# A change to a kernel

A Trainium2 kernel in raw Bass. Each change is traced through the code before it is run; then its result is given, and at the end why.

## The inputs

From the reference program:

~~~python
kernel_name = 'mk_cond_seq_d2_seqx_r4_9a159a'
~~~

The reference program's inputs, by name, type and shape:

~~~text
x: float32 [64, 64, 256]
cond_1024: float32 [64, 256]
mask_BxS_bf0: bool [64, 64]
L0_cond_Wqkv: float32 [256, 768]
L0_cond_Wproj: float32 [256, 256]
L0_cond_bproj: float32 [256]
L0_cond_W1: float32 [256, 1024]
L0_cond_b1: float32 [1024]
L0_cond_W2: float32 [1024, 256]
L0_cond_b2: float32 [256]
L0_cond_g1: float32 [256]
L0_cond_be1: float32 [256]
L0_cond_g2: float32 [256]
L0_cond_be2: float32 [256]
L0_cond_Wada: float32 [256, 1536]
L0_cond_bada: float32 [1536]
L1_cond_w_adaln1: float32 [512, 256]
L1_cond_b_adaln1: float32 [512]
L1_cond_w_adaln2: float32 [512, 256]
L1_cond_b_adaln2: float32 [512]
L1_cond_wq: float32 [256, 256]
L1_cond_bq: float32 [256]
L1_cond_wk: float32 [256, 256]
L1_cond_bk: float32 [256]
L1_cond_wv: float32 [256, 256]
L1_cond_bv: float32 [256]
L1_cond_wo: float32 [256, 256]
L1_cond_bo: float32 [256]
L1_cond_w1: float32 [1024, 256]
L1_cond_b1: float32 [1024]
L1_cond_w2: float32 [256, 1024]
L1_cond_b2: float32 [256]
~~~

## The kernel

This version passes the check below. Parts that the changes do not touch are left out, as marked.

~~~python
from contextlib import ExitStack
import numpy as np
import concourse.bass as bass
from concourse import mybir
F32 = mybir.dt.float32
F32R = mybir.dt.float32r
BF16 = mybir.dt.bfloat16
U8 = mybir.dt.uint8
ALU = mybir.AluOpType
ACT = mybir.ActivationFunctionType
AX = mybir.AxisListType
P = 128
NSEQ, S, D = 64, 64, 256
H, HD = 16, 16
MLP = 1024
BS = 8
NB = NSEQ // BS
BT = BS * S
NT = BT // P
KT = D // P
MC = MLP // P
PAIRS = P // (2 * HD)
PP = H // 4
VW = 4 * HD + 2
# ... lines 25 to 29 left out
COLS = {}
# ... lines 31 to 36 left out
ROWS = ("bproj_0", "bproj_1", "b2_0", "b2_1", "bada_gt_a", "bada_gt_m")
class Step:
    def __init__(self, attn, mlp, nxt, before_attn=None, before_mlp=None, late=False):
        self.attn, self.mlp, self.nxt = attn, mlp, nxt
        self.before_attn, self.before_mlp, self.late = before_attn, before_mlp, late
def even_step(i):
    return Step((2 * i - 1, 0, i), (2 * i - 2, 1, i - 2), (2 * i, 1, i - 1), (1, i - 2), (0, i - 1))
def odd_step(i, last=False):
    nxt = (2 * i + 1, 1, i) if last else (2 * i + 1, 0, i + 1)
# ... lines 46 to 48 left out
    step(Step((1, 0, 1), (0, 0, 0), (2, 1, 0), (0, 0), None, late=True))
# ... lines 50 to 57 left out
def wait(eng, sem, value):
    if isinstance(value, int) and value <= 0:
        return
    eng.wait_ge(sem, value)
def build(nc, a, out):
    with ExitStack() as ctx:
        def sb(name, shape, dt=F32):
            return ctx.enter_context(nc.sbuf_tensor(name, shape, dt))
        def sem(name):
            return ctx.enter_context(nc.semaphore(name))
        def sems(name):
            return [sem(f"{name}_l0"), sem(f"{name}_l1")]
        ident = sb("ident", [P, P])
# ... lines 71 to 73 left out
        rows = sb("rows", [P, len(ROWS), D])
        wqkv = [[sb(f"wqkv{l}_{part}", [P, KT, 3 * D], F32R) for part in ("hi", "lo")] for l in range(2)]
        wproj = [sb(f"wproj{l}", [P, KT, D]) for l in range(2)]
        w1 = [[sb(f"w1_{l}_{part}", [P, KT, MLP], F32R) for part in ("hi", "lo")] for l in range(2)]
        w2 = [sb(f"w2_{l}", [P, MC, D]) for l in range(2)]
        mod_mul = sb("mod_mul", [P, 2, 2, KT, NSEQ])
        mod_add = sb("mod_add", [P, 2, 2, KT, NSEQ])
        carrier = sb("carrier", [P, 1])
        gelu_carrier = sb("gelu_carrier", [P, 1])
        bk_par = sb("bk_par", [P, 2])
# ... lines 84 to 89 stand in the diff
        x_attn = [sb(f"x_attn{l}", [P, NT, D]) for l in range(2)]
        xn = sb("xn", [P, NT, D])
        xm = [sb(f"xm_{part}", [P, KT, BT], F32R) for part in ("hi", "lo")]
        gate_bias = sb("gate_bias", [P, 2, D])
        gate_a = sb("gate_a", [P, NT, D])
# ... lines 95 to 98 left out
        qexp = sb("qexp", [P, KT, BS, PAIRS, S])
        kpar = sb("kpar", [P, KT, 2, BT])
        vals = sb("vals", [P, BS, PP, VW])
# ... lines 102 to 110 left out
        gate_m = sb("gate_m", [P, NT, D])
# ... lines 112 to 115 left out
        hid = sb("hid", [P, MC, BT])
        gated_m = sb("gated_m", [P, 2, D])
        tmp_mod = sb("tmp_mod", [P, 2, BT])
        wada = hid[:, 0:6, :].rearrange("p a b -> p (a b)").rearrange("p (k n) -> p k n", k=KT)
        wad1 = probsT[:, :, :].rearrange("p k n -> p (k n)").rearrange("p (k n) -> p k n", k=KT)
        wad2 = attnT[:, :, :].rearrange("p k n -> p (k n)").rearrange("p (k n) -> p k n", k=KT)
        stage_wqkv = [[x_in[1][:, :, :].rearrange("p t d -> p (t d)")[:, 0:3 * D], x_attn[1][:, :, :].rearrange("p t d -> p (t d)")[:, 0:3 * D]],
                      [hid[:, 4:7, :].rearrange("p a b -> p (a b)")[:, k * 3 * D:(k + 1) * 3 * D] for k in range(KT)]]
        stage_w1 = [[hid[:, 2 * k:2 * k + 2, :].rearrange("p a b -> p (a b)") for k in range(KT)],
# ... lines 125 to 127 left out
        def attn_to(l, b):
            return x_attn[0 if isinstance(b, int) and b == NB - 1 else l]
        def mlp_to(l, b):
            return x_in[1] if l == 0 else attn_to(l, b)
        bank_s = [ctx.enter_context(nc.psum_tensor(f"bank_s{i}", [P, 512], F32)) for i in range(2)]
        bank_t = [ctx.enter_context(nc.psum_tensor(f"bank_t{i}", [P, 512], F32)) for i in range(2)]
        bank_o = [ctx.enter_context(nc.psum_tensor(f"bank_o{i}", [P, 512], F32)) for i in range(2)]
        bank_l = [ctx.enter_context(nc.psum_tensor(f"bank_l{i}", [P, 512], F32)) for i in range(2)]
# ... lines 136 to 143 stand in the diff
        silu_ready, mods_done, gates_done, fold_done = sem("silu_ready"), sem("mods_done"), sem("gates_done"), sem("fold_done")
        tables_ready, gates_ready = sem("tables_ready"), sem("gates_ready")
        x_loaded, gate_a_loaded, gate_m_loaded = sem("x_loaded"), sem("gate_a_loaded"), sem("gate_m_loaded")
        pad_loaded, pad_ready = sem("pad_loaded"), sem("pad_ready")
        stored = sem("stored")
        stats_done_a, var_done_a, rstd_done_a, xn_done_a = sem("stats_done_a"), sem("var_done_a"), sem("rstd_done_a"), sem("xn_done_a")
        aggr_done_a = sem("aggr_done_a")
        xnT_done_a, mod_mul_a, mod_add_a = sem("xnT_done_a"), sem("mod_mul_a"), sem("mod_add_a")
        hi_done_a, lo_done_a, hi_done_m, lo_done_m = sem("hi_done_a"), sem("lo_done_a"), sem("hi_done_m"), sem("lo_done_m")
        wqkv_hi, wqkv_lo, w1_hi, w1_lo = sems("wqkv_hi"), sems("wqkv_lo"), sems("w1_hi"), sems("w1_lo")
        qk_done, v_done = sem("qk_done"), sem("v_done")
        q_act, q_dve, k_act, k_dve = sem("q_by_act"), sem("q_by_dve"), sem("k_by_act"), sem("k_by_dve")
        v_act, v_dve = sem("v_by_act"), sem("v_by_dve")
        scores_done, max_done, shifted, probs_ready = sem("scores_done"), sem("max_done"), sem("shifted"), sem("probs_ready")
        probsT_done, probsT_ready, pv_done, recip_done = sem("probsT_done"), sem("probsT_ready"), sem("pv_done"), sem("recip_done")
        attn_n_ready, attn_nT_done, attnT_ready = sem("attn_n_ready"), sem("attn_nT_done"), sem("attnT_ready")
        proj_done = sem("proj_done")
        res_a_ready, attn_out = sems("res_a_ready"), sems("attn_out")
        block1_ready = sem("block1_ready")
        proj_gated = sem("proj_gated")
        proj_read = [proj_gated, attn_out[1]]
        bias_a, bias_m = sem("gated_bias_a"), sem("gated_bias_m")
        stats_done_m, aggr_done_m, var_done_m, rstd_done_m, xn_done_m = sem("stats_done_m"), sem("aggr_done_m"), sem("var_done_m"), sem("rstd_done_m"), sem("xn_done_m")
        xnT_done_m, mod_mul_m, mod_add_m = sem("xnT_done_m"), sem("mod_mul_m"), sem("mod_add_m")
        up_done, gelu_done, down_done = sem("up_done"), sem("gelu_done"), sem("down_done")
        res_m_ready, mlp_out = sems("res_m_ready"), sems("mlp_out")
        down_gated = sem("down_gated")
        down_read = [down_gated, mlp_out[1]]
        x_v = a["x"].rearrange("(b t p) d -> b p t d", t=NT, p=P)
        out_v = out.rearrange("(b t p) d -> b p t d", t=NT, p=P)
        gate_v = gate_dram.rearrange("g (b t s) d -> g b s t d", t=NT, s=2)
        def col(name, k=0):
            at = COLS[name][0] + k
            return cols[:, at:at + 1]
        def row(name):
            return rows[:, ROWS.index(name), :]
        block = ctx.enter_context(nc.Block())
        @block.sync
        def _(sp):
            def load_x(b):
                sp.dma_start(attn_in(0, b)[:, :, :], x_v[b]).then_inc(x_loaded, 16)
            def load_gate(which, dst, b, loaded):
                for s in range(2):
                    src = gate_v[which, b, s]
                    sp.dma_start(dst[s * S:(s + 1) * S, :, :], src.unsqueeze(0).to_broadcast([S, NT, D])).then_inc(loaded, 8 * 2)
            def load_pad(at):
                sp.dma_start(pad_u8[:, :], a["pad"][bass.ds(at, BT)].unsqueeze(0).to_broadcast([P, BT])).then_inc(pad_loaded, 16)
# ... lines 191 to 202 stand in the diff
            sp.dma_start(wad1, a["wad1"].rearrange("(k p) n -> p k n", p=P)).then_inc(wad1_loaded, 16)
            sp.dma_start(wad2, a["wad2"].rearrange("(k p) n -> p k n", p=P)).then_inc(wad1_loaded, 16)
# ... lines 205 to 211 stand in the diff
            sp.wait_ge(gates_ready, 2)
            sp.dma_start(gate_dram.rearrange("g s d -> s g d"), gates[:, :, :]).then_inc(stored, 16)
            sp.wait_ge(stored, 16)
            load_gate(0, gate_a, 0, gate_a_loaded)
            load_gate(1, gate_m, 0, gate_m_loaded)
            sp.wait_ge(wqkv_lo[0], KT)
            load_x(1)
            load_pad(0)
            sp.wait_ge(w1_lo[0], KT)
            load_stage(stage_w1[1], "w1_1", w1_loaded[1])
            def step(st):
                if st.attn:
                    _, l, b = st.attn
                    more = not (isinstance(b, int) and b == NB - 1)
# ... lines 226 to 231 stand in the diff
                    wait(sp, attn_out[0], NT * (b + 1))
                    if isinstance(b, int) and b == 0:
                        load_x(2)
                    elif not (isinstance(b, int) and b == 1):
                        load_x(b + 1)
                    load_gate(0, gate_a, b + 1, gate_a_loaded)
                if st.attn and l == 1 and more:
                    wait(sp, pad_ready, b + 1)
                if st.mlp and lm == 0 and not (isinstance(bm, int) and bm == NB - 1):
                    wait(sp, down_gated, NT * (bm + 1))
                    load_gate(1, gate_m, bm + 1, gate_m_loaded)
# ... lines 243 to 249 stand in the diff
            def first_use(sem_, value=16):
                if sem_.name not in seen:
                    seen.add(sem_.name)
                    pe.wait_ge(sem_, value)
            def norm_transposes(n, xn_done, done, banks, free):
                wait(pe, xn_done, NT * (n + 1))
                for k in range(KT):
                    free(k)
# ... lines 258 to 267 stand in the diff
                return mm
            def transposes_a(n, after_step=None):
                def free(k):
                    if after_step is not None:
                        wait(pe, shifted, BS * after_step + 7 + k)
                norm_transposes(n, xn_done_a, xnT_done_a, bank_s, free)
            def transposes_m(m):
                def free(k):
                    if m_before[0] is not None:
                        lp, bp = m_before[0]
                        wait(pe, down_read[lp], NT * bp + 3 + k)
                norm_transposes(m, xn_done_m, xnT_done_m, bank_l, free)
            m_before = [None]
# ... lines 281 to 293 stand in the diff
                    if t == 2:
                        wait(pe, q_act, 6 * n + 3)
                        wait(pe, q_dve, 2 * n + 1)
                    if t == 3:
                        wait(pe, k_act, 2 * n + 2)
                    split_products(v_at[t], lambda k, w, x: xm[x][:, k, t * P:(t + 1) * P], lambda k, w, x: wqkv[l][w][:, k, 2 * D:3 * D]).then_inc(v_done, 1)
            def scores(n, l, b, s):
# ... lines 301 to 309 left out
                bank = bank_s[s % 2]
                mask = causal[:, :] if l == 0 else pad_bf[:, s * S:(s + 1) * S]
                pe.matmul(bank[:, :].rearrange("p (g k) -> p g k", k=S), identb[:, :], mask.unsqueeze(1).to_broadcast([P, H // 2, S]), start=True, stop=False)
                for j in range(KT):
                    for u in range(2):
                        pp = 2 * j + u
                        mm = pe.matmul(bank[:, pp * P:(pp + 1) * P].rearrange("p (e k) -> p e k", e=2), qexp[:, j, s, 2 * u:2 * u + 2, :].rearrange("p a q -> p (a q)"),
                                       kpar[:, j, :, s * S:(s + 1) * S], start=False, stop=(pp == PP - 1))
                mm.then_inc(scores_done, 1)
            def probs_transposes(n, s):
# ... lines 320 to 325 left out
                for pp in range(PP):
                    mm = pe.transpose(bank_t[s % 2][:, pp * P:(pp + 1) * P], probs[:, s % 4, pp * P:(pp + 1) * P], ident[:, :])
                mm.then_inc(probsT_done, 1)
            def pv(n, l, s, before):
                if isinstance(n, int) and n == 0 and s == 0:
                    pe.wait_ge(gates_ready, 2)
# ... lines 332 to 338 left out
                for pp in range(PP):
                    mm = pe.matmul(bank_o[s % 2][:, pp * VW:(pp + 1) * VW], probsT[:, s % 2, pp * P:(pp + 1) * P], vals[:, s, pp, :], start=True, stop=True)
                mm.then_inc(pv_done, 1)
            def attn_transpose(n, s):
                wait(pe, attn_n_ready, 16 * n + 2 * s + 2)
                pe.transpose(bank_o[s % 2][:, OT0:OT0 + P], attn_n[:, s % 2, :, :, :].rearrange("p a e d -> p (a e d)"), ident[:, :]).then_inc(attn_nT_done, 1)
            def project(n, l, t):
                first_use(wproj_loaded[l])
                wait(pe, attnT_ready, BS * n + 2 * t + 2)
                for k in range(KT):
                    mm = pe.matmul(bank_o[0][:, 0:D], attnT[:, k, t * P:(t + 1) * P], wproj[l][:, k, :], start=(k == 0), stop=(k == KT - 1))
                mm.then_inc(proj_done, 1)
            def up(m, l, c):
# ... lines 352 to 407 stand in the diff
                    transposes_m(m)
# ... lines 409 to 423 stand in the diff
                for g in range(1, BS // 2):
                    if g != 2:
                        scores(n, l, b, 2 * g)
                    if st.mlp and g == 1:
                        up(m, lm, 4)
# ... lines 429 to 453 left out
                    project(n, l, g - 1)
                for s in (6, 7):
                    probs_transposes(n, s)
                if st.nxt and not st.late:
                    transposes_a(st.nxt[0], after_step=n)
                if st.mlp:
                    down(m, lm, bm, 3, 0, 4)
# ... lines 461 to 472 stand in the diff
            pe.wait_ge(cols_loaded, 16)
            pe.wait_ge(zeroed, 3)
            schedule(pe, step)
        @block.vector
        def _(dve):
# ... lines 478 to 481 left out
            def variances(n, st_, mv, ve, done, aggr, var, read):
# ... lines 483 to 486 left out
                    dve.bn_aggr(mv[:, t, :], st_[:, t, :]).then_inc(aggr, 1)
                wait(dve, aggr, NT * (n + 1))
                dve.tensor_scalar(ve[:, :], mv[:, :, 1], EPS, None, ALU.add).then_inc(var, 1)
            def normalise(n, x, mv, rstd, rstd_done, done):
# ... lines 491 to 510 stand in the diff
                    dve.tensor_tensor(xm[1][:, k, :], tmp_mod[:, k, :], xm[0][:, k, :].bitcast(F32), ALU.subtract).then_inc(lo, 1)
            def weights_rest(stages, w, hi, lo):
                for k in range(KT):
                    dve.wait_ge(hi, k + 1)
                    dve.tensor_tensor(w[1][:, k, :], stages[k], w[0][:, k, :].bitcast(F32), ALU.subtract).then_inc(lo, 1)
            def tile_stats_a(n, l, b, t):
                arrived = (x_loaded, 16 * (b + 1)) if l == 0 else (mlp_out[0], NT * b + t + 1)
# ... lines 518 to 521 left out
                for t in range(NT):
                    tile_stats_a(n, l, b, t)
                variances_a(n)
# ... lines 525 to 532 stand in the diff
                variances(m, stats_m, mv_m, ve_m, stats_done_m, aggr_done_m, var_done_m, xn_done_m)
            def normalise_mlp(m, l, b, n):
                wait(dve, xnT_done_a, KT * (n + 1))
                normalise(m, attn_to(l, b), mv_m, rstd_m, rstd_done_m, xn_done_m)
            def queries(n, l, j):
                wait(dve, qk_done, 4 * n + 2 * j + 1)
                wait(dve, scores_done, BS * n)
                for pr in (3,):
                    r = slice(32 * pr, 32 * pr + 32)
                    dst, src = qexp[r, j, :, pr, :], q_bank[j][r, :].rearrange("p (s q) -> p s q", q=S)
# ... lines 543 to 547 left out
            def keys(n, l):
                wait(dve, qk_done, 4 * n + 4)
# ... lines 550 to 555 left out
            def values(n, t):
                wait(dve, v_done, NT * n + max(t + 1, 2))
                wait(dve, pv_done, BS * n)
                src = v_at[t][S:2 * S, :].rearrange("p (a b e d) -> p a b e d", a=PP, b=2, e=2)
# ... lines 560 to 574 left out
            def divide(n, s):
                bank = bank_o[s % 2][:, 0:PP * VW].rearrange("p (a w) -> p a w", a=PP)
# ... lines 577 to 580 left out
                for b in range(2):
                    r = slice(b * S, (b + 1) * S)
                    src = bank[r, :, b * 2 * HD:(b + 1) * 2 * HD].rearrange("p a (e d) -> p a e d", e=2)
                    dve.tensor_tensor(attn_n[r, s % 2, :, :, :], src, recip[r, s % 2, :, :].unsqueeze(3).to_broadcast([S, PP, 2, HD]), ALU.mult).then_inc(attn_n_ready, 1)
            def add_projection(n, l, b, t):
                wait(dve, proj_done, NT * n + t + 1)
                if l == 0:
                    wait(dve, gate_a_loaded, 32 * (b + 1))
                    dve.tensor_tensor(gated_a[:, t % 2, :], bank_o[0][:, 0:D], gate_a[:, t, :], ALU.mult).then_inc(proj_gated, 1)
                    wait(dve, proj_gated, NT * b + t + 1)
                    src = gated_a[:, t % 2, :]
                else:
                    src = bank_o[0][:, 0:D]
                wait(dve, res_a_ready[l], NT * b + t + 1)
                if isinstance(n, int) and n == 1:
                    dve.tensor_tensor(src, src, attn_in(l, b)[:, t, :], ALU.add).then_inc(block1_ready, 1)
                    return
                if l == 0:
                    wait(dve, mlp_out[0], NT * b)
                elif isinstance(b, int) and b == NB - 1:
                    dve.wait_ge(mlp_out[0], NT * NB)
                else:
                    wait(dve, stored, 16 * (b + 1))
                dve.tensor_tensor(attn_to(l, b)[:, t, :], src, attn_in(l, b)[:, t, :], ALU.add).then_inc(attn_out[l], 1)
            def take_place(t):
# ... lines 606 to 616 stand in the diff
                        dve.wait_ge(block1_ready, t + 1)
# ... lines 618 to 686 stand in the diff
                if st.mlp:
# ... lines 688 to 693 stand in the diff
                    if st.mlp and t == 2:
                        rest(m, hi_done_m, lo_done_m)
                    values(n, t)
# ... lines 697 to 704 stand in the diff
                    if not both_first:
                        tile_stats_m(n, l, b, t)
                    if st.mlp and t > 0:
                        add_down(m, lm, bm, t)
                        if st.late:
                            tile_stats_a(*st.nxt, t)
# ... lines 711 to 736 left out
                if st.nxt and not st.late:
                    rest(st.nxt[0], hi_done_a, lo_done_a)
                add_tiles(3)
                if st.late:
                    variances_a(st.nxt[0])
# ... lines 742 to 748 stand in the diff
        def _(act):
            def queries(n, l, j):
                wait(act, qk_done, 4 * n + 2 * j + 1)
                wait(act, scores_done, BS * n)
                for pr in (0, 1, 2):
                    r = slice(32 * pr, 32 * pr + 32)
                    bias = 0.0 if l == 0 else cols[r, COLS["bq"][0] + j:COLS["bq"][0] + j + 1]
                    act.activation(qexp[r, j, :, pr, :], q_bank[j][r, :].rearrange("p (s q) -> p s q", q=S), ACT.Identity, bias=bias).then_inc(q_act, 1)
            def keys(n, l):
                wait(act, qk_done, 4 * n + 2)
                for e, name in enumerate(("even", "odd")):
                    bias = 0.0 if l == 0 else bk_par[:, e:e + 1]
                    act.activation(kpar[:, 0, e, :], k_bank[0][:, :], ACT.Identity, bias=bias, scale=col(name)).then_inc(k_act, 1)
            def values(n, t):
                wait(act, v_done, NT * n + max(t + 1, 2))
                wait(act, pv_done, BS * n)
                src = v_at[t][0:S, :].rearrange("p (a b e d) -> p a b e d", a=PP, b=2, e=2)
                for e in range(2):
                    dst = vals[e * S:(e + 1) * S, 2 * t, :, 0:4 * HD].rearrange("p a (b e d) -> p a b e d", b=2, e=2)
                    act.activation(dst[:, :, :, e, :], src[:, :, :, e, :], ACT.Copy).then_inc(v_act, 1)
# ... lines 769 to 798 left out
            def weights_hi(stages, w, loaded, hi):
                act.wait_ge(loaded, 16 * KT)
                for k in range(KT):
                    act.activation(w[0][:, k, :], stages[k], ACT.Copy).then_inc(hi, 1)
# ... lines 803 to 811 left out
            def step(st):
                if st.mlp:
                    m, lm, bm = st.mlp
# ... lines 815 to 826 left out
                if st.mlp:
                    modulated_hi(m, mod_add_m, hi_done_m, (v_done, NT * (n + 1)))
                    load_gelu()
                    for c in range(MC // 2):
                        gelu(m, lm, c)
                exps(n, 0)
                exps(n, 1)
                for g in range(1, BS // 2):
                    read_probsT(n, 2 * g - 2)
# ... lines 836 to 845 stand in the diff
                    read_attnT(n, 2 * g - 2)
# ... lines 847 to 852 stand in the diff
                    modulated_hi(st.nxt[0], mod_add_a, hi_done_a)
                read_attnT(n, 6)
                read_attnT(n, 7)
                if isinstance(n, int) and n == 0:
                    weights_hi(stage_w1[1], w1[1], w1_loaded[1], w1_hi[1])
                if st.late:
# ... lines 859 to 861 left out
        def _(pool):
            def rstd(n, ve, out_, var, xn_done, done):
                wait(pool, var, n + 1)
                wait(pool, xn_done, NT * n)
                pool.tensor_tensor(out_[:, :], ve[:, :], half_neg[:, :], ALU.pow).then_inc(done, 1)
            def residual(l, b, kind, xn_done, count):
# ... lines 868 to 872 left out
                for t in range(NT):
                    if l == 0:
                        pool.tensor_tensor(gate_bias[:, t % 2, :], gate[:, t, :], bias, ALU.mult).then_inc(gated, 1)
# ... lines 876 to 883 stand in the diff
                    pool.wait_ge(hi, k + 1)
                    pool.tensor_tensor(w[1][:, k, :], stages[k], w[0][:, k, :].bitcast(F32), ALU.subtract).then_inc(lo, 1)
            def step(st):
                if st.mlp:
# ... lines 888 to 894 stand in the diff
                first = st.attn and isinstance(st.attn[0], int) and st.attn[0] == 0
                if st.nxt:
                    rstd(st.nxt[0], ve_a, rstd_a, var_done_a, xn_done_a, rstd_done_a)
                if first:
                    weights_rest(stage_w1[0], w1[0], w1_hi[0], w1_lo[0])
                    weights_rest(stage_wqkv[1], wqkv[1], wqkv_hi[1], wqkv_lo[1])
# ... lines 901 to 950 left out
~~~

## The check

Each version is built for the chip and then run in the instruction-level simulator with its race detector on. The run must end, and the outputs must be finite and agree with the reference within bounds. A version can fail by a data race, a semaphore race, a deadlock, NaN or inf, wrong values, a read of memory that it has not written, or a refusal by the build. The simulator fills memory that was never written with NaN and refuses most reads of bytes that still belong to an earlier tile.

## Change 1, to the kernel above

~~~diff
--- before.py
+++ after.py
@@ -84,6 +84,7 @@
         half_neg = sb("half_neg", [P, NT])
         condT = sb("condT", [P, KT, NSEQ])
         siluT = sb("siluT", [P, KT, NSEQ])
+        table_tmp = sb("table_tmp", [P, KT, NSEQ])
         col1 = sb("col1", [P, 8])
         gates = sb("gates", [NSEQ, 2, D])
         x_in = [sb("x_in", [P, NT, D]), sb("x_mid", [P, NT, D])]
@@ -136,8 +137,8 @@
         q_bank, k_bank = (bank_t[0], bank_s[0]), (bank_t[1], bank_s[1])
         v_at = (bank_o[1][:, 0:D], bank_o[1][:, D:2 * D], bank_t[0][:, 0:D], bank_t[1][:, 0:D])
         gate_dram = nc.dram_tensor("gate_table", [2, NSEQ, D], F32, kind="Internal").ap()
-        const_loaded, cond_loaded, cols_loaded = sem("const_loaded"), sem("cond_loaded"), sem("cols_loaded")
-        rows_loaded, wada_loaded, wad1_loaded = sem("rows_loaded"), sem("wada_loaded"), sem("wad1_loaded")
+        ident_loaded, const_loaded, cond_loaded, cols_loaded = sem("ident_loaded"), sem("const_loaded"), sem("cond_loaded"), sem("cols_loaded")
+        rows_loaded, wada_a_loaded, wada_loaded, wad1_loaded = sem("rows_loaded"), sem("wada_a_loaded"), sem("wada_loaded"), sem("wad1_loaded")
         wqkv_loaded, wproj_loaded, w1_loaded, w2_loaded = sems("wqkv_loaded"), sems("wproj_loaded"), sems("w1_loaded"), sems("w2_loaded")
         zeroed, setup_dve, setup_exp = sem("zeroed"), sem("setup_dve"), sem("setup_exp")
         bk_ready, pool_const = sem("bk_ready"), sem("pool_const")
@@ -191,12 +192,14 @@
             def load_stage(stages, name, loaded):
                 for k in range(KT):
                     sp.dma_start(stages[k], a[name][k * P:(k + 1) * P, :]).then_inc(loaded, 16)
+            wada_v = a["wada"].rearrange("(k p) n -> p k n", p=P)
             sp.dma_start(condT[:, :, :], a["condT"].rearrange("(k p) n -> p k n", p=P)).then_inc(cond_loaded, 16)
+            load_x(0)
+            sp.dma_start(wada[:, :, 0:2 * D], wada_v[:, :, 0:2 * D]).then_inc(wada_a_loaded, 16)
             sp.dma_start(cols[:, :], a["cols"]).then_inc(cols_loaded, 16)
-            sp.dma_start(ident[:, :], a["ident"]).then_inc(const_loaded, 16)
-            load_x(0)
-            sp.dma_start(wada, a["wada"].rearrange("(k p) n -> p k n", p=P)).then_inc(wada_loaded, 16)
+            sp.dma_start(ident[:, :], a["ident"]).then_inc(ident_loaded, 16)
             load_stage(stage_wqkv[0], "wqkv0", wqkv_loaded[0])
+            sp.dma_start(wada[:, :, 2 * D:], wada_v[:, :, 2 * D:]).then_inc(wada_loaded, 16)
             sp.dma_start(identb[:, :], a["identb"]).then_inc(const_loaded, 16)
             sp.dma_start(causal[:, :], a["causal"]).then_inc(const_loaded, 16)
             sp.dma_start(rows[:, :, :], a["rows"].unsqueeze(0).to_broadcast([P, len(ROWS), D])).then_inc(rows_loaded, 16)
@@ -205,7 +208,7 @@
             for l in range(2):
                 sp.dma_start(wproj[l][:, :, :], a[f"wproj{l}"].rearrange("(k p) n -> p k n", p=P)).then_inc(wproj_loaded[l], 16)
                 sp.dma_start(w2[l][:, :, :], a[f"w2_{l}"].rearrange("(k p) n -> p k n", p=P)).then_inc(w2_loaded[l], 16)
-            sp.wait_ge(mods_done, 1)
+            sp.wait_ge(mods_done, 2)
             sp.wait_ge(gates_done, 1)
             load_stage(stage_w1[0], "w1_0", w1_loaded[0])
             load_stage(stage_wqkv[1], "wqkv1", wqkv_loaded[1])
@@ -226,6 +229,11 @@
                 if st.mlp:
                     _, lm, bm = st.mlp
                     if lm == 1:
+                        if not st.attn:
+                            for t in range(NT):
+                                sp.wait_ge(mlp_out[1], NT * bm + t + 1)
+                                sp.dma_start(out_v[bm][:, t, :], attn_to(1, bm)[:, t, :]).then_inc(stored, 16)
+                            return
                         wait(sp, mlp_out[1], NT * (bm + 1))
                         sp.dma_start(out_v[bm], attn_to(1, bm)[:, :, :]).then_inc(stored, 16)
                 if st.attn and l == 0 and more:
@@ -243,7 +251,7 @@
                 if st.attn and l == 1 and more:
                     load_pad((b + 1) * BT)
             schedule(sp, step)
-            sp.wait_ge(stored, 16 * (NB + 1))
+            sp.wait_ge(stored, 16 * (NB + NT))
         @block.tensor
         def _(pe):
             seen = set()
@@ -258,10 +266,12 @@
                     for t in range(NT):
                         mm = pe.transpose(banks[k][:, t * P:(t + 1) * P], xn[:, t, k * P:(k + 1) * P], ident[:, :])
                     mm.then_inc(done, 1)
-            def split_products(out_, lhs, rhs, rest_ready=None):
+            def split_products(out_, lhs, rhs, hi_ready=None, rest_ready=None):
                 terms = ((0, 0), (1, 0), (0, 1))
-                passes = [(k, w, x) for w, x in terms[:2] for k in range(KT)] + [(k, *terms[2]) for k in range(KT)]
+                passes = [(k, w, x) for k in range(KT) for w, x in terms[:2]] + [(k, *terms[2]) for k in range(KT)]
                 for i, (k, w, x) in enumerate(passes):
+                    if hi_ready and x == 0 and w == 0:
+                        wait(pe, hi_ready[0], hi_ready[1] + k + 1)
                     if rest_ready and i == 2 * KT:
                         wait(pe, *rest_ready)
                     mm = pe.matmul(out_, lhs(k, w, x), rhs(k, w, x), start=(i == 0), stop=(i == len(passes) - 1))
@@ -281,13 +291,12 @@
             def qkv(n, l, st_mlp):
                 first_use(wqkv_hi[l], KT)
                 first_use(wqkv_lo[l], KT)
-                wait(pe, hi_done_a, KT * (n + 1))
                 wait(pe, mod_mul_a, KT * (n + 1))
                 for j in range(KT):
                     for c, bank in enumerate((q_bank[j], k_bank[j])):
                         at = c * D + j * P
                         split_products(bank[:, :], lambda k, w, x: wqkv[l][w][:, k, at:at + P], lambda k, w, x: xm[x][:, k, :],
-                                       (lo_done_a, KT * (n + 1)) if j == c == 0 else None).then_inc(qk_done, 1)
+                                       *(((hi_done_a, KT * n), (lo_done_a, KT * (n + 1))) if j == c == 0 else ())).then_inc(qk_done, 1)
                 if st_mlp:
                     transposes_m(st_mlp[0])
                 for t in range(NT):
@@ -352,56 +361,65 @@
                 first_use(w1_hi[l], KT)
                 first_use(w1_lo[l], KT)
                 if c == 0:
-                    wait(pe, hi_done_m, KT * (m + 1))
                     wait(pe, mod_mul_m, KT * (m + 1))
                 if c >= 2:
                     wait(pe, gelu_done, MC * m + c - 1)
                 split_products(bank_l[c % 2][:, :], lambda k, w, x: w1[l][w][:, k, c * P:(c + 1) * P], lambda k, w, x: xm[x][:, k, :],
-                               (lo_done_m, KT * (m + 1)) if c == 0 else None).then_inc(up_done, 1)
-            def down(m, l, b, t, first=0, end=MC):
+                               *(((hi_done_m, KT * m), (lo_done_m, KT * (m + 1))) if c == 0 else ())).then_inc(up_done, 1)
+            def down(m, l, b, t, first=0, end=MC, alone=False):
                 first_use(w2_loaded[l])
+                bank = bank_l[t % 2] if not alone else bank_s[t % 2]
                 if first == 0:
                     if t < 2:
-                        wait(pe, gelu_done, MC * (m + 1))
+                        if not alone:
+                            wait(pe, gelu_done, MC * (m + 1))
                     else:
                         wait(pe, down_read[l], NT * b + t - 1)
                 for c in range(first, end):
-                    mm = pe.matmul(bank_l[t % 2][:, 0:D], hid[:, c, t * P:(t + 1) * P], w2[l][:, c, :], start=(c == 0), stop=(c == MC - 1))
+                    if alone and t == 0:
+                        wait(pe, gelu_done, MC * m + c + 1)
+                    mm = pe.matmul(bank[:, 0:D], hid[:, c, t * P:(t + 1) * P], w2[l][:, c, :], start=(c == 0), stop=(c == MC - 1))
                 if end == MC:
                     mm.then_inc(down_done, 1)
+            def mods(bank, weights, vec):
+                for i, w in enumerate(weights):
+                    for j in range(KT):
+                        for k in range(KT):
+                            o0 = (i * KT + j) * NSEQ
+                            mm = pe.matmul(bank[:, o0:o0 + NSEQ], w[:, k, j * P:(j + 1) * P], vec[:, k, :], start=(k == 0), stop=(k == KT - 1))
+                mm.then_inc(mods_done, 1)
+            def mods_m0_and_gates():
+                pe.wait_ge(wada_loaded, 16)
+                pe.wait_ge(tables_ready, 1)
+                mods(bank_l[0], [wada[:, :, at * D:(at + 1) * D] for at in (4, 3)], siluT)
+                for g, at in enumerate((2, 5)):
+                    for k in range(KT):
+                        mm = pe.matmul(bank_o[0][0:NSEQ, g * D:(g + 1) * D], siluT[:, k, :], wada[:, k, at * D:(at + 1) * D], start=(k == 0), stop=(k == KT - 1))
+                mm.then_inc(gates_done, 1)
+            def mods_l1_and_fold():
+                pe.wait_ge(wad1_loaded, 32)
+                mods(bank_l[1], [w[:, :, h * D:(h + 1) * D] for w in (wad1, wad2) for h in range(2)], condT)
+                first_use(wproj_loaded[1])
+                pe.wait_ge(tables_ready, 2)
+                for k in range(KT):
+                    mm = pe.matmul(bank_l[0][:, 0:D], bv_wide[:, k, :], wproj[1][:, k, :], start=(k == 0), stop=(k == KT - 1))
+                mm.then_inc(fold_done, 1)
             pe.wait_ge(silu_ready, 1)
-            pe.wait_ge(wada_loaded, 16)
-            for which, at in enumerate((1, 0, 4, 3)):
-                for j in range(KT):
-                    for k in range(KT):
-                        c0 = at * D + j * P
-                        o0 = (which * KT + j) * NSEQ
-                        mm = pe.matmul(bank_s[0][:, o0:o0 + NSEQ], wada[:, k, c0:c0 + P], siluT[:, k, :], start=(k == 0), stop=(k == KT - 1))
-            mm.then_inc(mods_done, 1)
-            for g, at in enumerate((2, 5)):
-                for k in range(KT):
-                    mm = pe.matmul(bank_o[0][0:NSEQ, g * D:(g + 1) * D], siluT[:, k, :], wada[:, k, at * D:(at + 1) * D], start=(k == 0), stop=(k == KT - 1))
-            mm.then_inc(gates_done, 1)
-            pe.wait_ge(wad1_loaded, 32)
-            for which in range(4):
-                w = (wad1, wad2)[which // 2]
-                for j in range(KT):
-                    for k in range(KT):
-                        c0 = (which % 2) * D + j * P
-                        o0 = (which * KT + j) * NSEQ
-                        mm = pe.matmul(bank_l[0][:, o0:o0 + NSEQ], w[:, k, c0:c0 + P], condT[:, k, :], start=(k == 0), stop=(k == KT - 1))
-            mm.then_inc(mods_done, 1)
-            pe.wait_ge(const_loaded, 48)
-            pe.wait_ge(tables_ready, 1)
+            pe.wait_ge(wada_a_loaded, 16)
+            mods(bank_l[0], [wada[:, :, at * D:(at + 1) * D] for at in (1, 0)], siluT)
+            pe.wait_ge(ident_loaded, 16)
             transposes_a(0)
+            pe.wait_ge(const_loaded, 32)
             def step(st):
                 m_before[0] = st.before_mlp
                 if st.mlp and isinstance(st.mlp[0], int) and st.mlp[0] == 0:
-                    pe.wait_ge(tables_ready, 3)
+                    pe.wait_ge(tables_ready, 4)
                 if st.attn:
                     n, l, b = st.attn
                     before = (*(st.before_attn or (None, None)), b)
                     qkv(n, l, st.mlp)
+                    if isinstance(n, int) and n == 0:
+                        mods_m0_and_gates()
                 if st.mlp:
                     m, lm, bm = st.mlp
                 if not st.attn:
@@ -409,15 +427,12 @@
                     for c in range(MC):
                         up(m, lm, c)
                     for t in range(NT):
-                        down(m, lm, bm, t)
+                        down(m, lm, bm, t, alone=True)
                     return
                 for s in (0, 1):
                     scores(n, l, b, s)
                 if isinstance(n, int) and n == 0:
-                    first_use(wproj_loaded[1])
-                    for k in range(KT):
-                        mm = pe.matmul(bank_l[1][:, 0:D], bv_wide[:, k, :], wproj[1][:, k, :], start=(k == 0), stop=(k == KT - 1))
-                    mm.then_inc(fold_done, 1)
+                    mods_l1_and_fold()
                 if st.mlp:
                     for c in range(MC // 2):
                         up(m, lm, c)
@@ -461,12 +476,17 @@
                 for s in (6, 7):
                     pv(n, l, s, before)
                 if st.mlp:
-                    down(m, lm, bm, 3, 4, MC if st.late else 6)
+                    down(m, lm, bm, 3, 4, 6)
                 for s in (6, 7):
                     attn_transpose(n, s)
-                if st.mlp and not st.late:
-                    down(m, lm, bm, 3, 6, MC)
-                project(n, l, 3)
+                if st.late:
+                    down(m, lm, bm, 3, 6, 7)
+                    project(n, l, 3)
+                    down(m, lm, bm, 3, 7, MC)
+                else:
+                    if st.mlp:
+                        down(m, lm, bm, 3, 6, MC)
+                    project(n, l, 3)
                 if st.nxt and st.late:
                     transposes_a(st.nxt[0], after_step=n)
             bv_wide = cols[:, COLS["bv"][0]:COLS["bv"][0] + KT].unsqueeze(2).to_broadcast([P, KT, P])
@@ -491,20 +511,27 @@
                 wait(dve, rstd_done, n + 1)
                 for t in range(NT):
                     dve.tensor_scalar(xn[:, t, :], x[:, t, :], mv[:, t, 0:1], rstd[:, t:t + 1], ALU.subtract, ALU.mult).then_inc(done, 1)
-            def modulate(n, l, b, norm, banks, xnT_done, mul, add, last=None):
+            def modulate(n, l, b, norm, banks, xnT_done, mul, add, last=None, soon=False):
                 if last:
                     wait(dve, *last)
-                for k in range(KT):
+                def times(k):
                     wait(dve, xnT_done, KT * n + k + 1)
                     src = banks[k][:, :].rearrange("p (s q) -> p s q", q=S)
                     tmp = tmp_mod[:, k, :].rearrange("p (s q) -> p s q", q=S)
                     factor = mod_mul[:, l, norm, k, bass.ds(BS * b, BS)].unsqueeze(2).to_broadcast([P, BS, S])
                     dve.tensor_tensor(tmp, src, factor, ALU.mult).then_inc(mul, 1)
-                for k in range(KT):
+                def plus(k):
                     wait(dve, mul, KT * n + k + 1)
                     tmp = tmp_mod[:, k, :].rearrange("p (s q) -> p s q", q=S)
                     term = mod_add[:, l, norm, k, bass.ds(BS * b, BS)].unsqueeze(2).to_broadcast([P, BS, S])
                     dve.tensor_tensor(tmp, tmp, term, ALU.add).then_inc(add, 1)
+                for k in range(KT):
+                    times(k)
+                    if soon:
+                        plus(k)
+                if not soon:
+                    for k in range(KT):
+                        plus(k)
             def rest(n, hi, lo):
                 for k in range(KT):
                     wait(dve, hi, KT * n + k + 1)
@@ -525,8 +552,8 @@
             def normalise_a(n, l, b, m=-1):
                 wait(dve, xnT_done_m, KT * (m + 1))
                 normalise(n, attn_in(l, b), mv_a, rstd_a, rstd_done_a, xn_done_a)
-            def modulate_a(n, l, b, m=None):
-                modulate(n, l, b, 0, bank_s, xnT_done_a, mod_mul_a, mod_add_a, None if m is None else (lo_done_m, KT * (m + 1)))
+            def modulate_a(n, l, b, m=None, soon=False):
+                modulate(n, l, b, 0, bank_s, xnT_done_a, mod_mul_a, mod_add_a, None if m is None else (lo_done_m, KT * (m + 1)), soon)
             def tile_stats_m(m, l, b, t):
                 tile_stats(m, attn_to(l, b), t, (attn_out[l], NT * b + t + 1), stats_m, stats_done_m, aggr_done_m)
             def variances_m(m):
@@ -606,11 +633,11 @@
                 dve.wait_ge(block1_ready, t + 1)
                 dve.wait_ge(mlp_out[0], t + 1)
                 dve.tensor_copy(x_attn[0][:, t, :], gated_a[:, t % 2, :]).then_inc(attn_out[0], 1)
-            def add_down(m, l, b, t):
+            def add_down(m, l, b, t, banks=bank_l):
                 wait(dve, down_done, NT * m + t + 1)
                 if l == 0:
                     wait(dve, gate_m_loaded, 32 * (b + 1))
-                    dve.tensor_tensor(gated_m[:, t % 2, :], bank_l[t % 2][:, 0:D], gate_m[:, t, :], ALU.mult).then_inc(down_gated, 1)
+                    dve.tensor_tensor(gated_m[:, t % 2, :], banks[t % 2][:, 0:D], gate_m[:, t, :], ALU.mult).then_inc(down_gated, 1)
                     wait(dve, down_gated, NT * b + t + 1)
                     src = gated_m[:, t % 2, :]
                     if isinstance(b, int) and b == 0:
@@ -618,69 +645,69 @@
                     else:
                         wait(dve, attn_out[1], NT * (b - 1) + t + 1)
                 else:
-                    src = bank_l[t % 2][:, 0:D]
+                    src = banks[t % 2][:, 0:D]
                 wait(dve, res_m_ready[l], NT * b + t + 1)
                 dve.tensor_tensor(mlp_to(l, b)[:, t, :], src, attn_to(l, b)[:, t, :], ALU.add).then_inc(mlp_out[l], 1)
-            dve.memset(qexp[:, :, :, :, :], 0.0).then_inc(zeroed, 1)
-            dve.memset(vals[:, :, :, :], 0.0).then_inc(zeroed, 1)
             dve.wait_ge(setup_exp, 1)
             dve.tensor_scalar(siluT[:, :, :], siluT[:, :, :], 1.0, None, ALU.add).then_inc(setup_dve, 1)
             dve.wait_ge(setup_dve, 1)
             dve.reciprocal(siluT[:, :, :], siluT[:, :, :]).then_inc(setup_dve, 1)
             dve.wait_ge(setup_dve, 2)
             dve.tensor_tensor(siluT[:, :, :], siluT[:, :, :], condT[:, :, :], ALU.mult).then_inc(silu_ready, 1)
-            dve.wait_ge(zeroed, 2)
-            for e in range(2):
-                i = dve.memset(vals[e * S:(e + 1) * S, :, :, 4 * HD + e:4 * HD + e + 1], 1.0)
-            i.then_inc(zeroed, 1)
             stats_a(0, 0, 0)
             normalise_a(0, 0, 0)
             dve.wait_ge(cols_loaded, 16)
             for i, name in enumerate(("bada_sc_a", "bada_sc_m", "sc1_1", "sc2_1")):
                 at = COLS[name][0]
                 dve.tensor_scalar(col1[:, 2 * i:2 * i + 2], cols[:, at:at + 2], 1.0, None, ALU.add).then_inc(setup_dve, 1)
+            def table_l0(norm, g, be, sh):
+                earlier = 6 + 4 * norm
+                for k in range(KT):
+                    sc_ps = bank_l[0][:, k * NSEQ:(k + 1) * NSEQ]
+                    one = col1[:, 2 * norm + k:2 * norm + k + 1]
+                    dve.tensor_scalar(mod_mul[:, 0, norm, k, :], sc_ps, one, col(g, k), ALU.add, ALU.mult).then_inc(setup_dve, 1)
+                    dve.tensor_scalar(table_tmp[:, k, :], sc_ps, one, col(be, k), ALU.add, ALU.mult).then_inc(setup_dve, 1)
+                for k in range(KT):
+                    sh_ps = bank_l[0][:, (KT + k) * NSEQ:(KT + k + 1) * NSEQ]
+                    dve.wait_ge(setup_dve, earlier + 2 * k + 2)
+                    i = dve.scalar_tensor_tensor(out=mod_add[:, 0, norm, k, :], in0=sh_ps, scalar=col(sh, k), in1=table_tmp[:, k, :], op0=ALU.add, op1=ALU.add)
+                i.then_inc(tables_ready, 1)
+            def table_m0_and_gates():
+                dve.wait_ge(mods_done, 2)
+                dve.wait_ge(tables_ready, 1)
+                table_l0(1, "g2", "be2", "bada_sh_m")
+                dve.wait_ge(gates_done, 1)
+                dve.wait_ge(rows_loaded, 16)
+                for g, name in enumerate(("bada_gt_a", "bada_gt_m")):
+                    dve.tensor_tensor(gates[:, g, :], bank_o[0][0:NSEQ, g * D:(g + 1) * D], rows[0:NSEQ, ROWS.index(name), :], ALU.add).then_inc(gates_ready, 1)
+            def tables_l1_and_fold():
+                dve.wait_ge(mods_done, 3)
+                for norm, sh in enumerate(("sh1_1", "sh2_1")):
+                    for k in range(KT):
+                        sc_ps = bank_l[1][:, (2 * norm * KT + k) * NSEQ:(2 * norm * KT + k + 1) * NSEQ]
+                        sh_ps = bank_l[1][:, ((2 * norm + 1) * KT + k) * NSEQ:((2 * norm + 1) * KT + k + 1) * NSEQ]
+                        dve.tensor_scalar(mod_mul[:, 1, norm, k, :], sc_ps, col1[:, 4 + 2 * norm + k:5 + 2 * norm + k], None, ALU.add)
+                        i = dve.tensor_scalar(mod_add[:, 1, norm, k, :], sh_ps, col(sh, k), None, ALU.add)
+                i.then_inc(tables_ready, 1)
+                dve.wait_ge(fold_done, 1)
+                dve.tensor_tensor(row("bproj_1"), bank_l[0][:, 0:D], row("bproj_1"), ALU.add).then_inc(tables_ready, 1)
+            weights_rest(stage_wqkv[0], wqkv[0], wqkv_hi[0], wqkv_lo[0])
             dve.wait_ge(setup_dve, 6)
             dve.wait_ge(mods_done, 1)
-            n_tab = 6
-            for norm, (g, be, sh) in enumerate((("g1", "be1", "bada_sh_a"), ("g2", "be2", "bada_sh_m"))):
-                for k in range(KT):
-                    sc_ps = bank_s[0][:, (2 * norm * KT + k) * NSEQ:(2 * norm * KT + k + 1) * NSEQ]
-                    sh_ps = bank_s[0][:, ((2 * norm + 1) * KT + k) * NSEQ:((2 * norm + 1) * KT + k + 1) * NSEQ]
-                    one = col1[:, 2 * norm + k:2 * norm + k + 1]
-                    dve.tensor_scalar(mod_mul[:, 0, norm, k, :], sc_ps, one, col(g, k), ALU.add, ALU.mult).then_inc(setup_dve, 1)
-                    dve.tensor_scalar(tmp_mod[:, k, norm * NSEQ:(norm + 1) * NSEQ], sc_ps, one, col(be, k), ALU.add, ALU.mult).then_inc(setup_dve, 1)
-                    n_tab += 2
-                    dve.wait_ge(setup_dve, n_tab)
-                    i = dve.scalar_tensor_tensor(out=mod_add[:, 0, norm, k, :], in0=sh_ps, scalar=col(sh, k), in1=tmp_mod[:, k, norm * NSEQ:(norm + 1) * NSEQ],
-                                                 op0=ALU.add, op1=ALU.add)
-            i.then_inc(tables_ready, 1)
+            table_l0(0, "g1", "be1", "bada_sh_a")
             dve.wait_ge(tables_ready, 1)
-            modulate_a(0, 0, 0)
-            weights_rest(stage_wqkv[0], wqkv[0], wqkv_hi[0], wqkv_lo[0])
+            modulate_a(0, 0, 0, soon=True)
             rest(0, hi_done_a, lo_done_a)
-            dve.wait_ge(gates_done, 1)
-            dve.wait_ge(rows_loaded, 16)
-            for g, name in enumerate(("bada_gt_a", "bada_gt_m")):
-                dve.tensor_tensor(gates[:, g, :], bank_o[0][0:NSEQ, g * D:(g + 1) * D], rows[0:NSEQ, ROWS.index(name), :], ALU.add).then_inc(gates_ready, 1)
-            dve.wait_ge(mods_done, 2)
-            for norm, sh in enumerate(("sh1_1", "sh2_1")):
-                for k in range(KT):
-                    sc_ps = bank_l[0][:, (2 * norm * KT + k) * NSEQ:(2 * norm * KT + k + 1) * NSEQ]
-                    sh_ps = bank_l[0][:, ((2 * norm + 1) * KT + k) * NSEQ:((2 * norm + 1) * KT + k + 1) * NSEQ]
-                    dve.tensor_scalar(mod_mul[:, 1, norm, k, :], sc_ps, col1[:, 4 + 2 * norm + k:5 + 2 * norm + k], None, ALU.add)
-                    i = dve.tensor_scalar(mod_add[:, 1, norm, k, :], sh_ps, col(sh, k), None, ALU.add)
-            i.then_inc(tables_ready, 1)
-            dve.wait_ge(tables_ready, 2)
             def step(st):
                 m = None
                 if st.mlp:
                     m, lm, bm = st.mlp
                 if not st.attn:
                     normalise_mlp(m, lm, bm, m)
-                    modulate(m, lm, bm, 1, bank_l, xnT_done_m, mod_mul_m, mod_add_m)
+                    modulate(m, lm, bm, 1, bank_l, xnT_done_m, mod_mul_m, mod_add_m, soon=True)
                     rest(m, hi_done_m, lo_done_m)
                     for t in range(NT):
-                        add_down(m, lm, bm, t)
+                        add_down(m, lm, bm, t, bank_s)
                     return
                 n, l, b = st.attn
                 queries(n, l, 0)
@@ -688,6 +715,10 @@
                     normalise_mlp(m, lm, bm, n)
                 queries(n, l, 1)
                 keys(n, l)
+                if isinstance(n, int) and n == 0:
+                    table_m0_and_gates()
+                if isinstance(n, int) and n == 1:
+                    dve.wait_ge(tables_ready, 4)
                 if st.mlp:
                     modulate(m, lm, bm, 1, bank_l, xnT_done_m, mod_mul_m, mod_add_m, (lo_done_a, KT * (n + 1)))
                 for t in range(NT):
@@ -697,8 +728,7 @@
                 shift(n, 0)
                 shift(n, 1)
                 if isinstance(n, int) and n == 0:
-                    dve.wait_ge(fold_done, 1)
-                    dve.tensor_tensor(row("bproj_1"), bank_l[1][:, 0:D], row("bproj_1"), ALU.add).then_inc(tables_ready, 1)
+                    tables_l1_and_fold()
                 def add_tiles(t):
                     both_first = st.mlp and lm == l == 0
                     add_projection(n, l, b, t)
@@ -742,7 +772,7 @@
                 variances_m(n)
                 if st.late:
                     normalise_a(*st.nxt, m)
-                    modulate_a(*st.nxt, m)
+                    modulate_a(*st.nxt, m, soon=True)
                     rest(st.nxt[0], hi_done_a, lo_done_a)
             schedule(dve, step)
         @block.scalar
@@ -836,10 +866,6 @@
                     read_probsT(n, 2 * g - 1)
                     exps(n, 2 * g)
                     exps(n, 2 * g + 1)
-                    if isinstance(n, int) and n == 0 and g == 1:
-                        weights_hi(stage_w1[0], w1[0], w1_loaded[0], w1_hi[0])
-                    if isinstance(n, int) and n == 0 and g == 2:
-                        weights_hi(stage_wqkv[1], wqkv[1], wqkv_loaded[1], wqkv_hi[1])
                     if st.mlp and g == 1:
                         for c in (4, 5, 6):
                             gelu(m, lm, c)
@@ -847,6 +873,10 @@
                     read_attnT(n, 2 * g - 1)
                     if st.mlp and g == 1:
                         gelu(m, lm, 7)
+                    if isinstance(n, int) and n == 0 and g == 1:
+                        weights_hi(stage_w1[0], w1[0], w1_loaded[0], w1_hi[0])
+                    if isinstance(n, int) and n == 0 and g == 2:
+                        weights_hi(stage_wqkv[1], wqkv[1], wqkv_loaded[1], wqkv_hi[1])
                 read_probsT(n, 6)
                 read_probsT(n, 7)
                 if st.nxt and not st.late:
@@ -876,8 +906,14 @@
                         wait(pool, gated, NT * b + t + 1)
                     pool.tensor_tensor(x[:, t, :], x[:, t, :], gate_bias[:, t % 2, :] if l == 0 else bias, ALU.add).then_inc(ready[l], 1)
             pool.memset(half_neg[:, :], -0.5).then_inc(pool_const, 1)
+            pool.memset(vals[:, :, :, :], 0.0).then_inc(zeroed, 1)
             pool.wait_ge(pool_const, 1)
             rstd(0, ve_a, rstd_a, var_done_a, xn_done_a, rstd_done_a)
+            pool.memset(qexp[:, :, :, :, :], 0.0).then_inc(zeroed, 1)
+            pool.wait_ge(zeroed, 2)
+            for e in range(2):
+                i = pool.memset(vals[e * S:(e + 1) * S, :, :, 4 * HD + e:4 * HD + e + 1], 1.0)
+            i.then_inc(zeroed, 1)
             pool.wait_ge(rows_loaded, 16)
             def weights_rest(stages, w, hi, lo):
                 for k in range(KT):
@@ -888,7 +924,7 @@
                     m, lm, bm = st.mlp
                 if st.attn:
                     if isinstance(st.attn[0], int) and st.attn[0] == 2:
-                        pool.wait_ge(tables_ready, 3)
+                        pool.wait_ge(tables_ready, 4)
                     residual(st.attn[1], st.attn[2], "a", xn_done_a, NT * (st.attn[0] + 1))
                 if st.mlp:
                     residual(lm, bm, "m", xn_done_m, NT * (m + 1))
~~~

### Trace

1. Hunks in order.
- `table_tmp`: 512 bytes per partition. New semaphores `ident_loaded`, `wada_a_loaded`.
- SP: `wada` (in `hid`) is loaded in two parts, `ident` gets its own semaphore, and the wait is now `mods_done` 2.
- SP's last step stores tile by tile, and the final `stored` bound is `16 * (NB + NT)`.
- `split_products`: new pass order, a wait per k on hi. `qkv` and `up` pass it.
- `down(alone=True)`: `bank_s`, a gelu wait per c.
- PE tables: `mods` in `bank_l[0]`, again in `bank_l[0]`, then `bank_l[1]`; fold in `bank_l[0]`; gates in `bank_o[0]`.
- PE late step: `down` 3 is split around `project`.
- DVE: `modulate(soon)`, `add_down(banks)`, memsets removed, tables split, `weights_rest` moved ahead of `modulate_a`.
- ACT: two `weights_hi` calls move later within g. Pool: the memsets arrive, `tables_ready` 4.

2. DMA counts. `const_loaded` now has identb and causal, 2*16 = 32, and PE waits for 32. `ident_loaded` is waited at 16 before `transposes_a(0)`. The first `wada` part covers columns 0:2D, and the first mods use at = 1, 0. The second covers 2D:6D, and at = 4, 3, 2, 5 follow `wada_loaded` 16. Every byte has a waited writer. The Trainium skill's DMA page says only the full count means that all data landed; each wait is the full sum.

3. Is `hid` overwritten too early? SP waits `mods_done` 2 and `gates_done` 1 before `load_stage(stage_w1[0])`. The second mods increment is the m0 one, and the gates matmuls follow it with `gates_done`. All reads of `wada` are then finished.

4. `wad1`/`wad2` lie in `probsT` and `attnT`, now read inside step 0 after scores 0 and 1. ACT overwrites `probsT` only after a probs transpose, which PE issues after `mods_l1_and_fold`; matmuls complete in order by the TensorE page. `attnT` comes later still.

5. Bank reuse.
- mods 1 writes `bank_l[0]` columns 0:256. DVE reads it in `table_l0(0)`, whose last instruction brings `tables_ready` to 1; PE waits for that before the m0 mods.
- m0 is read by `table_l0(1)`, giving 2. The fold writes `bank_l[0]` after `pe.wait_ge(tables_ready, 2)`.
- l1 mods write `bank_l[1]` up to column 512, exactly one bank; DVE reads after `mods_done` 3, while PE is in `bank_l[0]`.
- The fold read gives 4. Step 1's `transposes_m` into `bank_l` follows PE's wait for 4.
- Gates in `bank_o[0]`: qkv's v targets are `bank_o[1]` and `bank_t`; `pv(0)` waits `gates_ready` 2.
- `transposes_a(0)` uses `bank_s`, which no table uses now; `q_bank[1]` = `bank_s[0]` is written after `mod_mul_a` reaches 2.

6. Column layout. For weights (1, 0), scale sits at k*64 and shift at (2+k)*64, as `table_l0` reads them. l1 order is wad1 h0, h1, wad2 h0, h1; DVE reads scale at `2*norm*KT+k` and shift at `(2*norm+1)*KT+k`. Both agree.

7. `setup_dve`: 2 from silu, 4 from col1 = 6. Norm 0 raises it 7 to 10, with waits 8 and 10. Norm 1 has `earlier` = 10, increments to 14, waits 12 and 14. Rewriting `table_tmp` for norm 1 follows `wait_ge(tables_ready, 1)`, so the readers of norm 0 are done.

8. Does step 0 deadlock? DVE: queries, keys, then mods 2. PE reaches those after v products, which need `q_act`, `q_dve`, `k_act`, all supplied before DVE's wait. PE then needs `tables_ready` 1 (given) and 2 only after scores 0 and 1. DVE gives 2, then gates, values, shifts, and only then waits for mods 3 and the fold, which PE issues right after scores 1. No cycle. SP's gate loads precede its wait for `w1_lo[0]`, so DVE's `gate_a_loaded` is met even with ACT's later `weights_hi`.

9. DVE now waits `wqkv_hi[0]` before `modulate_a(0)`. Could ACT call `modulated_hi(0)` before `weights_hi(stage_wqkv[0])`? That would be a cycle. ACT's prologue order is in left-out lines, so this stays open; no printed line shows the bad order.

10. Pool memsets. vals, `rstd(0)`, qexp, wait `zeroed` 2, then the ones: count 3. Does the single increment cover both ones memsets? The GPSIMD page says that each core finishes its share of N before N+1, so completion of the second covers the first. Rewriting vals waits for the first memset. ACT and DVE write qexp and vals only after `qk_done` or `v_done`, which PE produces after `zeroed` 3. Pool reaches SBUF only, so the operands are legal. `rstd(0)` depends on DVE stats, which need no zeroed value.

11. `split_products`: passes are (0,0,0), (0,1,0), (1,0,0), (1,1,0), (0,0,1), (1,0,1). The hi waits occur at k = 0 and 1 with `KT*n + 1` and `+2`; the lo wait is at i = 4. Sole start and stop are the first and last. At n = 1 the waits are 3 and 4. Is `bank_t[0]` still being read by ACT when hi k = 0 alone releases PE? ACT issues `modulated_hi` after `read_probsT(n, 7)`, so even k = 0 implies those reads.

12. `soon`: times(0), plus(0) waiting KT*n+1, times(1), plus(1) waiting KT*n+2. Same counts on both semaphores; `tmp_mod` halves are disjoint per k.

13. Late step: `down` 3 runs c = 4, 5, then 6, `project`, 7 with stop and the increment. The group in `bank_l[1]` is open while `project` starts one in `bank_o[0]`; the PSUM page's zero region is one bank, so no bits are lost. DVE adds projection 3 first, then down 3, matching PE.

14. Last step, m = 15, bm = 7. t = 0 waits gelu 121 to 128, so t = 1 finds all of `hid`. t = 2 waits `mlp_out[1]` >= 28+1, t = 3 waits 30: the prior reads of `bank_s[0]` and `bank_s[1]`. Earlier DVE reads of scores precede `xn_done_m` in DVE order. `gelu` reads `bank_l`, a different bank. DVE reads `banks[t % 2]` = `bank_s`.

15. Stores: gate table 1, blocks 0 to 6 give 7, last block 4 = 12 = NB + NT. Each tile store waits 28+t+1 and reads `x_attn[0]` tile t after it is written. The DVE wait on `stored` for b = 6 is 112, met by the table and six blocks before the last step. The return skips the whole-block store, which the tile stores replace, and attention work that is absent.

16. `tables_ready` totals 1, 2, 3, 4. PE at m = 0, DVE at n = 1 and Pool at n = 2 wait for 4, so `row("bproj_1")` is final for Pool. Space grows 512 bytes; the total cannot be formed from the printed lines.

17. No fault appears in the printed lines. The riskiest new access is reusing `bank_l[0]` for three table results, closed by `pe.wait_ge(tables_ready, 1)` and `pe.wait_ge(tables_ready, 2)`. The unseen ACT prologue order and other unseen waits keep some doubt. The forecast is a pass.

Verdict before the run: it passes the check (chance of passing: 86 in 100).

### Result

The version passed the check.

## Why change 1 passed

A near version failed with a semaphore race:

~~~text
SemaphoreRace: PE (I-176) waits for semaphore $104 wada_loaded >= 16, which can be met by SP (I-54) (incremented it to 16) and also by SP (I-59) (incremented it to 32): on hardware the wait may pass after either.
~~~

From that version to this one:

~~~diff
--- before.py
+++ after.py
@@ -138,6 +138,6 @@
         v_at = (bank_o[1][:, 0:D], bank_o[1][:, D:2 * D], bank_t[0][:, 0:D], bank_t[1][:, 0:D])
         gate_dram = nc.dram_tensor("gate_table", [2, NSEQ, D], F32, kind="Internal").ap()
-        const_loaded, cond_loaded, cols_loaded = sem("const_loaded"), sem("cond_loaded"), sem("cols_loaded")
-        rows_loaded, wada_loaded, wad1_loaded = sem("rows_loaded"), sem("wada_loaded"), sem("wad1_loaded")
+        ident_loaded, const_loaded, cond_loaded, cols_loaded = sem("ident_loaded"), sem("const_loaded"), sem("cond_loaded"), sem("cols_loaded")
+        rows_loaded, wada_a_loaded, wada_loaded, wad1_loaded = sem("rows_loaded"), sem("wada_a_loaded"), sem("wada_loaded"), sem("wad1_loaded")
         wqkv_loaded, wproj_loaded, w1_loaded, w2_loaded = sems("wqkv_loaded"), sems("wproj_loaded"), sems("w1_loaded"), sems("w2_loaded")
         zeroed, setup_dve, setup_exp = sem("zeroed"), sem("setup_dve"), sem("setup_exp")
@@ -196,7 +196,7 @@
             sp.dma_start(condT[:, :, :], a["condT"].rearrange("(k p) n -> p k n", p=P)).then_inc(cond_loaded, 16)
             load_x(0)
-            sp.dma_start(wada[:, :, 0:2 * D], wada_v[:, :, 0:2 * D]).then_inc(wada_loaded, 16)
+            sp.dma_start(wada[:, :, 0:2 * D], wada_v[:, :, 0:2 * D]).then_inc(wada_a_loaded, 16)
             sp.dma_start(cols[:, :], a["cols"]).then_inc(cols_loaded, 16)
-            sp.dma_start(ident[:, :], a["ident"]).then_inc(const_loaded, 16)
+            sp.dma_start(ident[:, :], a["ident"]).then_inc(ident_loaded, 16)
             load_stage(stage_wqkv[0], "wqkv0", wqkv_loaded[0])
             sp.dma_start(wada[:, :, 2 * D:], wada_v[:, :, 2 * D:]).then_inc(wada_loaded, 16)
@@ -390,5 +390,5 @@
                 mm.then_inc(mods_done, 1)
             def mods_m0_and_gates():
-                pe.wait_ge(wada_loaded, 32)
+                pe.wait_ge(wada_loaded, 16)
                 pe.wait_ge(tables_ready, 1)
                 mods(bank_l[0], [wada[:, :, at * D:(at + 1) * D] for at in (4, 3)], siluT)
@@ -406,8 +406,9 @@
                 mm.then_inc(fold_done, 1)
             pe.wait_ge(silu_ready, 1)
-            pe.wait_ge(wada_loaded, 16)
+            pe.wait_ge(wada_a_loaded, 16)
             mods(bank_l[0], [wada[:, :, at * D:(at + 1) * D] for at in (1, 0)], siluT)
-            pe.wait_ge(const_loaded, 48)
+            pe.wait_ge(ident_loaded, 16)
             transposes_a(0)
+            pe.wait_ge(const_loaded, 32)
             def step(st):
                 m_before[0] = st.before_mlp
~~~

One place where this change can break is the split of the `wada` load. The tensor queue starts `mods` on columns `0:2 * D` while the DMA of `wada[:, :, 2 * D:]` may still be in flight.

In the near version both DMAs raise `wada_loaded`, and PE waits `wada_loaded >= 16` before the first `mods`. The message states the rule: that wait (I-176) can be met by I-54 and also by I-59, the increments to 16 and to 32. These are the two `wada` loads, since no other printed DMA raises `wada_loaded`, and five loads apart in the SP order fits 54 and 59.

The DMA page gives the chip side. Engine completions of two DMAs that share a semaphore can add up to 16 before the first has fully landed, so `mods` could read unfilled weights (not run).

The passing version gives the first part its own semaphore, `then_inc(wada_a_loaded, 16)`, waited by `pe.wait_ge(wada_a_loaded, 16)`. `wada_loaded` then has one increment of 16, and `mods_m0_and_gates` waits for exactly that.

`ident` gets the same treatment. `ident_loaded` is waited at 16 before `transposes_a(0)`, and `const_loaded` carries two loads waited at their full sum, 32. The near version's `const_loaded` wait of 48 was also a full sum, over three loads, so the message does not concern it.

The trace in hindsight. The forecast was right. Step 2 decided it: it matches each wait to its DMAs and finds "each wait is the full sum", which is what keeps `wada_loaded` and `wada_a_loaded` unambiguous. It does not say that a shared semaphore would have raced, and step 17 ranks the reuse of `bank_l[0]` as riskier.

Recounted: 2*2*64 = 256 columns for the first tables, 512 for the second layer's; `setup_dve` 6, 10, 14; gelu waits 121 to 128; 1 + 7 + 4 = 12 stores.

Step 9 rested on left-out ACT lines. The pass settles its doubt: no cycle arises from DVE waiting on `wqkv_hi[0]` before `modulate_a(0)`.

To carry over. When one load is split so that a consumer can start on the first part, check that the early wait's semaphore is raised by no other DMA whose increment is ordered neither after that wait nor after the increments that it counts; without such an order, an intermediate value of a shared count does not say which load has landed.
